# A change to a kernel

A Trainium2 kernel in raw Bass. Each change is traced through the code before it is run; then its result is given, and at the end why.

## The inputs

From the reference program:

~~~python
kernel_name = 'mk_prb_d1_jaxref_r4_3e92ba'
~~~

The reference program's inputs, by name, type and shape:

~~~text
L0_attn_u: float32 [16, 1024, 256]
L0_attn_in_proj_w: float32 [1156, 256]
L0_attn_conv_w: float32 [640, 4]
L0_attn_conv_b: float32 [640]
L0_attn_dt_bias: float32 [4]
L0_attn_A_log: float32 [4]
L0_attn_D: float32 [4]
L0_attn_x_norm_w: float32 [256]
L0_attn_x_norm_b: float32 [256]
L0_attn_rms_w: float32 [512]
L0_attn_out_proj_w: float32 [256, 512]
L0_ffn_w_gate: float32 [704, 256]
L0_ffn_w_up: float32 [704, 256]
L0_ffn_w_down: float32 [256, 704]
~~~

## The kernel

This version passes the check below. Parts that the changes do not touch are left out, as marked.

~~~python
from contextlib import ExitStack
import concourse.bass as bass
from concourse import mybir
F32 = mybir.dt.float32
U32 = mybir.dt.uint32
ALU = mybir.AluOpType
ACT = mybir.ActivationFunctionType
AX = mybir.AxisListType
P = 128
TILES = 4
BLOCK = P * TILES
HALVES = 2
TAPS = 4
# ... lines 14 to 24 left out
    def plus(self, n):
        return Place(self.seq, self.off + n)
class Signal:
    def __init__(self, sem, per, unit=1):
        self.sem, self.per, self.unit = sem, per, unit
        self.credit = per * unit
    def at(self, place, n=None):
        n = self.per - 1 if n is None else n
        return self.sem, place.count(self.per * self.unit, (self.per + n + 1) * self.unit)
class Banks:
    def __init__(self, filled, setup, jobs):
        self.filled_sem = filled
        self.slot, self.per = {}, [0] * len(filled)
        self.order = [[name for name, b in jobs if b == bank] for bank in range(len(filled))]
        self.read_by = {}
        for name, bank in jobs:
            self.slot[name] = (bank, self.per[bank])
            self.per[bank] += 1
        ahead = [name for name, _ in jobs if name[0] == "next"]
        self.before = list(self.per)
        self.setup = []
        for bank in setup:
            self.setup.append((bank, self.before[bank]))
# ... lines 48 to 52 left out
    def filled(self, place, *name):
        b, i = self.slot[name]
        return self.filled_sem[b], place.count(self.per[b], self.before[b] + i + 1)
# ... lines 56 to 62 left out
def build(nc, u, in_proj_w, conv_w, conv_b, dt_bias, A_log, D_skip, x_norm_w, x_norm_b, rms_w,
          out_proj_w, w_gate, w_up, w_down, out):
    SEQS, LEN, DIM = u.shape
    INNER = out_proj_w.shape[1]
    HEADS = A_log.shape[0]
    FF = w_gate.shape[0]
    CONV = conv_w.shape[0]
    STATE = (CONV - INNER) // 2
    KT = DIM // P
    ZT = INNER // P
    XT = CONV // P
    assert LEN == HALVES * BLOCK and INNER == HEADS * P and HEADS == ZT and 2 * STATE == P
    MT = ZT + XT + 1
# ... lines 76 to 83 left out
    with ExitStack() as ctx:
# ... lines 85 to 88 left out
        win_t = sb("win_t", [P, KT, DT0 + HEADS])
        wgu_t = sb("wgu_t", [P, KT, 2 * FF])
        wdown_t = sb("wdown_t", [P, FT, DIM])
        wout_t = sb("wout_t", [P, ZT, DIM])
        ident = sb("ident", [P, P])
        upto = sb("upto", [P, P])
        after = sb("after", [P, P])
# ... lines 96 to 101 left out
        cw = sb("cw", [P, XT, TAPS])
        cb = sb("cb", [P, XT])
        d_bc = sb("d_bc", [P, HEADS])
# ... lines 105 to 123 left out
        u2n = sb("u2n", [P, TILES, DIM])
# ... lines 125 to 128 left out
        u2t = sb("u2t", [P, KT, BLOCK])
        xqt = sb("xqt", [P, KT, BLOCK])
        dtr = sb("dtr", [P, TILES * HEADS])
        dtn = sb("dtn", [P, TILES * HEADS])
        dte = sb("dte", [P, TILES * HEADS])
        dtw = sb("dtw", [P, TILES * HEADS])
        dtl = sb("dtl", [P, TILES * HEADS])
# ... lines 136 to 142 left out
        zs = arena[:, 3 * part:3 * part + ZT * BLOCK].rearrange("p (m i) -> p m i", m=ZT)
        xraw = sb("xraw", [P, HALVES, XT, TAPS - 1 + BLOCK])
        xc = sb("xc", [P, XT, BLOCK])
        ct = sb("ct", [STATE, BLOCK])
        xd = sb("xd", [P, ZT, BLOCK])
# ... lines 148 to 152 left out
        state = sb("state", [STATE, 2, HEADS, P])
        kept = sb("kept", [STATE, HEADS, P])
        g = sb("g", [P, 2, HEADS, P])
        gsq = sb("gsq", [P, 2, HEADS, P])
        rq = sb("rq", [P, 2])
        rg = sb("rg", [P, 2])
        sg = sb("sg", [P, FF])
        hv = sb("hv", [P, 2, FF])
        he = sb("he", [P, 2, FF])
        hs = sb("hs", [P, 2, HB])
        hrs = sb("hrs", [P, 2, HB])
# ... lines 164 to 197 stand in the diff
        a_down = a_up + FT * DIM
        a_end = a_down + 2 * FF
        raw_in = arena[:, a_in:a_out].rearrange("p (m d) -> p m d", m=MT)
        raw_out = arena[:, a_out:a_gate].rearrange("p (m d) -> p m d", m=2)
        raw_gate = arena[:, a_gate:a_up].rearrange("p (m d) -> p m d", m=FT)
        raw_up = arena[:, a_up:a_down].rearrange("p (m d) -> p m d", m=FT)
# ... lines 204 to 206 left out
        assert a_end <= 4 * part and max(a_end - a_gate, MT * DIM) <= HALVES * XT * (TAPS - 1 + BLOCK)
        moves = []
        for k in range(KT):
            for m0 in range(0, MT, 4):
                ms = range(m0, min(m0 + 4, MT))
                n = (min(m0 * P + 4 * P, DT0 + HEADS)) - m0 * P
                moves.append(([raw_in[:, m, k * P:(k + 1) * P] for m in ms], n, P,
                              win_t[:, k, m0 * P:m0 * P + n]))
            for raw, c0 in ((raw_gate, 0), (raw_up, FF)):
                for m0 in range(0, FT, 4):
                    ms = range(m0, min(m0 + 4, FT))
                    n = min(m0 * P + 4 * P, FF) - m0 * P
                    moves.append(([raw[:, m, k * P:(k + 1) * P] for m in ms], n, P,
                                  wgu_t[:, k, c0 + m0 * P:c0 + m0 * P + n]))
        for k0 in range(0, ZT, 2):
            moves.append(([raw_out[:, m, k * P:(k + 1) * P] for k in (k0, k0 + 1) for m in range(2)],
                          2 * DIM, P, wout_t[:, k0:k0 + 2, :].rearrange("p k d -> p (k d)")))
        for k0 in range(0, FT, 1):
            w = P if k0 < FT - 1 else FR
            moves.append(([raw_down[:, m, k0 * P:k0 * P + w] for m in range(2)], DIM, w,
                          wdown_t[0:w, k0, :]))
        bank = Banks([sem(f"bank{b}_filled") for b in range(8)],
                     [n % 8 for n in range(len(moves) + 1)], jobs)
# ... lines 230 to 250 left out
        u2n_done = signal("u2n_done", 1)
# ... lines 252 to 259 left out
        minus_abs_done = signal("minus_abs_done", 1)
        one_plus_done = signal("one_plus_done", 1)
# ... lines 262 to 264 left out
        tap_done = signal("tap_done", XT * (TAPS - 1))
# ... lines 266 to 279 left out
        yd_done = signal("yd_done", TILES)
        g_done = signal("g_done", TILES)
        state_done = signal("state_done", TILES)
        xc_round = signal("xc_round", 1)
        u2t_done = signal("u2t_done", KT)
        xqt_done = signal("xqt_done", KT)
        dte_done = signal("dte_done", 1)
        dtl_done = signal("dtl_done", 1)
# ... lines 288 to 291 left out
        zs_done = signal("zs_done", ZT)
        xc_done = signal("xc_done", XT)
        xd_done = signal("xd_done", ZT)
# ... lines 295 to 297 left out
        gsq_done = signal("gsq_done", TILES)
# ... lines 299 to 301 left out
        xq_done = signal("xq_done", 1)
# ... lines 303 to 311 left out
        bank.read_by = {("dt",): (dtr_done, 0, 0)}
        for n, m in enumerate(x_order):
            bank.read_by["x", m] = (tap3_done, 0, n)
        for m in range(ZT):
            bank.read_by["z", m] = (zs_done, 0, m)
        for k in range(KT):
            bank.read_by["next", "u", k] = (u2t_done, 1, k)
            bank.read_by["next", "q", k] = (xqt_done, 1, k)
        for t in range(TILES):
            for j in range(2):
                bank.read_by["gate", t, j] = (sg_done, 0, 2 * t + j)
                bank.read_by["up", t, j] = (h_done, 0, 2 * t + j)
                bank.read_by["ht", t, j] = (ht_done, 0, 2 * t + j)
            for name, by in (("seg", decay_done), ("cum", carry_done), ("xtok", xdt_done), ("score", bw_done),
                             ("sumsq", rq_done), ("out", out_done), ("y", yd_done), ("state", state_done)):
# ... lines 327 to 336 left out
        def _(sp):
# ... lines 338 to 349 left out
            def body(at, h, more):
                if more:
                    nxt = at.plus(1)
# ... lines 353 to 356 left out
                sp.wait_ge(*xc_done.at(at, 0))
# ... lines 358 to 360 left out
                sp.wait_ge(*bank.filled(at.plus(-1), "score", TILES - 1))
                sp.dma_start(ct[:, :], xc[STATE:P, XT - 1, :]).then_inc(c_moved.sem, 16)
# ... lines 363 to 368 left out
        def _(pe):
# ... lines 370 to 373 left out
            for n, (srcs, width, rows, dst) in enumerate(moves):
# ... lines 375 to 377 left out
                for q, src in enumerate(srcs):
# ... lines 379 to 386 left out
            def turn(at, name, source, ready):
                for k in range(KT):
                    pe.wait_ge(*ready.at(at))
                    pe.wait_ge(*bank.emptied(at.plus(-1), "next", name, k))
                    for t in range(TILES):
                        mm = nc.tensor.transpose(banks[bank.of("next", name, k)][:, t * P:(t + 1) * P],
                                                 source[:, t, k * P:(k + 1) * P], ident[:, :])
                    mm.then_inc(bank.filled_sem[bank.of("next", name, k)], 1)
            def in_proj(at, name, col, m):
                b = bank.of(name, m)
                pe.wait_ge(*bank.emptied(at, name, m))
                for k in range(KT):
                    mm = nc.tensor.matmul(banks[b][:, :], win_t[:, k, col:col + P], u2t[:, k, :],
                                          start=(k == 0), stop=(k == KT - 1))
                mm.then_inc(bank.filled_sem[b], 1)
            def ffn_up(at, t):
                for j in range(2):
                    for name, c0 in (("gate", j * FH), ("up", FF + j * FH)):
                        b = bank.of(name, t, j)
                        pe.wait_ge(*bank.emptied(at, name, t, j))
                        for k in range(KT):
                            mm = nc.tensor.matmul(banks[b][:, 0:FH], xqt[:, k, t * P:(t + 1) * P],
                                                  wgu_t[:, k, c0:c0 + FH], start=(k == 0), stop=(k == KT - 1))
                        mm.then_inc(bank.filled_sem[b], 1)
            xv3 = xv[:, :].rearrange("p (t d) -> p t d", t=TILES)
            turn(start, "u", u2n, u2n_done)
            turn(start, "q", xv3, xq_done)
            def body(at, h, more):
                pe.wait_ge(*u2t_done.at(at))
                pe.wait_ge(*bank.emptied(at, "dt"))
                for t in range(TILES):
                    for k in range(KT):
                        mm = nc.tensor.matmul(banks[bank.of("dt")][:, t * HEADS:(t + 1) * HEADS],
                                              u2t[:, k, t * P:(t + 1) * P], win_t[:, k, DT0:DT0 + HEADS],
                                              start=(k == 0), stop=(k == KT - 1))
# ... lines 422 to 429 stand in the diff
                    b = bank.of("seg", t)
                    pe.wait_ge(*bank.emptied(at, "seg", t))
                    nc.tensor.matmul(banks[b][:, :], after[:, :], rows, start=True, stop=True).then_inc(bank.filled_sem[b], 1)
# ... lines 433 to 438 stand in the diff
                    cols = slice(t * P, (t + 1) * P)
                    b = bank.of("xtok", t)
                    pe.wait_ge(*xc_done.at(at))
                    pe.wait_ge(*bank.emptied(at, "xtok", t))
                    for m in range(ZT):
                        mm = nc.tensor.transpose(banks[b][:, m * P:(m + 1) * P], xc[:, m, cols], ident[:, :])
                    mm.then_inc(bank.filled_sem[b], 1)
                    b = bank.of("score", t)
                    pe.wait_ge(*c_moved.at(at))
                    pe.wait_ge(*bank.emptied(at, "score", t))
                    nc.tensor.transpose(banks[b][:, 0:P], xc[:, XT - 1, cols], ident[:, :])
                    nc.tensor.matmul(banks[b][:, P:2 * P], xc[0:STATE, XT - 1, cols], ct[:, cols],
                                     start=True, stop=True).then_inc(bank.filled_sem[b], 1)
                def scan_out(t):
# ... lines 453 to 460 left out
                    for m in range(HEADS):
                        mm = nc.tensor.matmul(banks[b][:, m * P:(m + 1) * P], xdt[:, t % 2, m], att[:, t % 2, m],
                                              start=True, stop=first)
                        if not first:
                            mm = nc.tensor.matmul(banks[b][:, m * P:(m + 1) * P], state[:, t % 2, m], ce[:, t % 2, m],
                                                  start=False, stop=True)
                    mm.then_inc(bank.filled_sem[b], 1)
                    b = bank.of("state", t)
                    pe.wait_ge(*bw_done.at(at, t))
                    pe.wait_ge(*bank.emptied(at, "state", t))
# ... lines 471 to 474 left out
                def h_turn(t):
                    pe.wait_ge(*hq_done.at(at, t))
                    for part_, ks in ((0, range(0, 4)), (1, range(4, FT))):
                        b = bank.of("ht", t, part_)
                        pe.wait_ge(*bank.emptied(at, "ht", t, part_))
                        for q, k in enumerate(ks):
                            w = P if k < FT - 1 else FR
                            mm = nc.tensor.transpose(banks[b][0:w, q * P:(q + 1) * P],
                                                     hv[:, t % 2, k * P:k * P + w], ident[:, :])
                        mm.then_inc(bank.filled_sem[b], 1)
                def output(t):
                    b = bank.of("sumsq", t)
                    pe.wait_ge(*gsq_done.at(at, t))
                    pe.wait_ge(*bank.emptied(at, "sumsq", t))
                    for m in range(ZT):
                        mm = nc.tensor.matmul(banks[b][:, 0:1], gsq[:, t % 2, m], ones[:, 0:1],
                                              start=(m == 0), stop=(m == ZT - 1))
                    mm.then_inc(bank.filled_sem[b], 1)
                    b = bank.of("out", t)
                    pe.wait_ge(*bank.emptied(at, "out", t))
                    for m in range(ZT):
                        nc.tensor.matmul(banks[b][:, 0:DIM], g[:, t % 2, m], wout_t[:, m, :],
                                         start=(m == 0), stop=(m == ZT - 1))
                    pe.wait_ge(*ht_done.at(at, 2 * t + 1))
                    for k in range(FT):
                        w = P if k < FT - 1 else FR
# ... lines 501 to 518 stand in the diff
        def _(act):
            for s in (xc_round, u2t_done, xqt_done, dte_done, dtl_done, xraw_done, tap3_done, decay_done, carry_done, zs_done,
                      xc_done, xd_done, sg_done, hc_done, ht_done, gsq_done):
                act.sem_inc(s.sem, s.credit)
            for dst, src in ((xw_bc, x_norm_w), (xb_bc, x_norm_b), (rw_bc, rms_w), (d_bc, D_skip), (a_bc, A_log)):
                act.dma_start(dst[:, :], src.unsqueeze(0).broadcast_to((P, src.shape[0]))).then_inc(params_in, 16)
# ... lines 525 to 529 left out
            act.activation(a_bc[:, :], a_bc[:, :], ACT.Exp).then_inc(a_exp, 1)
            for n, (srcs, width, rows, dst) in enumerate(moves):
                if n % 2:
                    act.wait_ge(*bank.setup_filled(n))
                    act.activation(dst, banks[bank.setup[n][0]][0:rows, 0:width], ACT.Copy).then_inc(moved[1], 1)
            def turned(at, name, dst, done, guard):
                for k in range(KT):
                    b = bank.of("next", name, k)
                    act.wait_ge(*bank.filled(at.plus(-1), "next", name, k))
                    if guard is not None:
                        act.wait_ge(*guard)
                    act.activation(dst[:, k, :], banks[b][:, :], ACT.Copy).then_inc(done.sem, 1)
            def x_round(at):
                act.wait_ge(*xe_done.at(at))
                act.activation(xe[:, :], xe[:, :], ACT.Relu, bias=round_bias[:, 0:1], scale=ROUND).then_inc(xc_round.sem, 1)
            def gates(at, t):
                for j in range(2):
                    b = bank.of("gate", t, j)
                    act.wait_ge(*bank.filled(at, "gate", t, j))
                    act.wait_ge(*(h_done.at(at, 2 * t - 2 + j) if t else h_done.at(at.plus(-1), 2 * TILES - 2 + j)))
                    act.activation(sg[:, j * FH:(j + 1) * FH], banks[b][:, 0:FH], ACT.Silu).then_inc(sg_done.sem, 1)
            act.wait_ge(consts_done, 4)
            x_round(start)
            turned(start, "u", u2t, u2t_done, None)
            turned(start, "q", xqt, xqt_done, None)
            def h_round(at, t):
# ... lines 556 to 565 stand in the diff
                    act.activation(xraw[:, 1, :, 0:TAPS - 1], xraw[:, 0, :, BLOCK:], ACT.Copy).then_inc(halo_done, 1)
                for n, m in enumerate(x_order):
                    b = bank.of("x", m)
                    act.wait_ge(*bank.filled(at, "x", m))
                    if n == 0:
                        act.wait_ge(*tap_done.at(at.plus(-1)))
                        act.wait_ge(*bank.filled(at.plus(-1), "score", TILES - 1))
                        act.wait_ge(*c_moved.at(at.plus(-1)))
                        act.wait_ge(*xd_done.at(at.plus(-1)))
                    act.activation(xraw[:, h, m, TAPS - 1:], banks[b][:, :], ACT.Identity,
# ... lines 576 to 581 stand in the diff
                    if t == 0:
                        act.wait_ge(*att_done.at(at.plus(-1)))
                        act.wait_ge(*bw_done.at(at.plus(-1)))
                        act.wait_ge(*ce_done.at(at.plus(-1)))
                        act.wait_ge(*kept_done.at(at.plus(-1)))
                    act.activation(decay[:, t].rearrange("p h i -> p (h i)"), banks[b][:, :], ACT.Exp).then_inc(decay_done.sem, 1)
# ... lines 588 to 614 stand in the diff
                        if t < 2:
                            act.wait_ge(*bank.filled(at.plus(-1), "out", TILES - 2 + t))
                        else:
                            act.wait_ge(*bank.filled(at, "out", t - 2))
                        c0 = (k0 - 4 * part_) * P
                        ins = act.activation(ht[0:rows, t % 2, k0:k1].rearrange("p k i -> p (k i)"),
                                             banks[b][0:rows, c0:c0 + (k1 - k0) * P], ACT.Copy)
                        if k1 != FT - 1:
# ... lines 623 to 638 stand in the diff
            for s in (rstd1_done, rstd2_done, xv_done, xq_done, da_done, da_upto_done, att_done, ce_done,
                      kept_done, hq_done, hv_done, rg_done):
                pool.sem_inc(s.sem, s.credit)
            pool.memset(raw_in[:, MT - 1], 0.0)
            pool.memset(raw_gate[:, FT - 1], 0.0)
            pool.memset(raw_up[:, FT - 1], 0.0).then_inc(zeros_done, 1)
# ... lines 645 to 660 left out
            def roots(at):
                pool.wait_ge(*mv_done.at(at))
                pool.tensor_tensor(rstd1[:, :], ve[:, :], minus_half[:, 0:TILES], ALU.pow).then_inc(rstd1_done.sem, 1)
                pool.wait_ge(*var2_done.at(at))
                pool.tensor_tensor(rstd2[:, :], ve2[:, :], minus_half[:, 0:TILES], ALU.pow).then_inc(rstd2_done.sem, 1)
            def spread(x, n):
                return x.unsqueeze(2).broadcast_to((P, n, FP4))
            def x_over_scale(at):
                pool.wait_ge(*xscale_done.at(at))
                pool.wait_ge(*bank.filled(at.plus(-2), "next", "q", KT - 1))
                pool.tensor_tensor(xv[:, :].rearrange("p (b e) -> p b e", e=FP4),
                                   xn[:, :, :].rearrange("p t (b e) -> p (t b) e", e=FP4),
                                   spread(xrs[:, :], TILES * WB), ALU.mult).then_inc(xv_done.sem, 1)
            def x_times_scale(at):
                pool.wait_ge(*xround_done.at(at))
                v = xv[:, :].rearrange("p (b e) -> p b e", e=FP4)
                pool.tensor_tensor(v, v, spread(xs[:, :], TILES * WB), ALU.mult).then_inc(xq_done.sem, 1)
            roots(start)
# ... lines 679 to 687 left out
            def h_times_scale(at, t):
                pool.wait_ge(*hround_done.at(at, t))
                v = hv[:, t % 2].rearrange("p (b e) -> p b e", e=FP4)
                pool.tensor_tensor(v, v, spread(hs[:, t % 2], HB), ALU.mult).then_inc(hq_done.sem, 1)
            def rms_root(at, t):
                pool.wait_ge(*rq_done.at(at, t))
                pool.tensor_tensor(rg[:, t % 2:t % 2 + 1], rq[:, t % 2:t % 2 + 1], minus_half[:, 0:1],
                                   ALU.pow).then_inc(rg_done.sem, 1)
            def body(at, h, more):
                pool.wait_ge(*dt_done.at(at))
                pool.tensor_tensor(da[:, :, :], dts[:, :, :], a_bc[:, :].unsqueeze(1).broadcast_to((P, TILES, HEADS)),
                                   ALU.mult).then_inc(da_done.sem, 1)
                pool.wait_ge(*da_done.at(at))
                for t in range(TILES):
                    if t == 0:
# ... lines 703 to 709 stand in the diff
                    if t < 2:
                        pool.wait_ge(*bank.filled(at.plus(-1), "state", TILES - 2 + t))
                    else:
                        pool.wait_ge(*bank.filled(at, "state", t - 2))
                    pool.tensor_tensor(att[:, t % 2], decay[:, t], scm[:, t % 2].unsqueeze(1).broadcast_to((P, HEADS, P)),
                                       ALU.mult).then_inc(att_done.sem, 1)
                    pool.wait_ge(*carry_done.at(at, t))
                    pool.wait_ge(*c_moved.at(at))
# ... lines 718 to 723 stand in the diff
                                           carry[:, t, :, P - 1:P].broadcast_to((STATE, HEADS, P)),
# ... lines 725 to 743 stand in the diff
        def _(dve):
            for s in (stats_done, mv_done, var2_done, rstd12_done, xn_done, u2n_done, xamax_done, xs_done, xrs_done,
                      xscale_done, xe_done, xt_done, xround_done, dtr_done, minus_abs_done, one_plus_done, lost_done, dt_rest_done, dt_done, tap_done, h_done, hamax_done, hs_done, hrs_done,
                      hscale_done, he_done, htm_done, hround_done, xdt_done, scm_done, bw_done, rq_done, mix_done,
                      out_done, yd_done, g_done, state_done):
# ... lines 749 to 789 left out
            link(dve.memset(xraw[:, 0, :, 0:TAPS - 1], 0.0))
            tap3 = cw[:, :, TAPS - 1]
            link(dve.tensor_tensor(bias_tap[:, :], bias[:, ZT:ZT + XT], tap3, ALU.mult))
# ... lines 793 to 799 left out
            for n, (srcs, width, rows, dst) in enumerate(moves):
# ... lines 801 to 806 left out
            def norm_stats(at, h):
                dve.wait_ge(*loaded.at(at))
                for t in range(TILES):
                    dve.bn_stats(stats[:, t], u_in[:, h, t]).then_inc(stats_done.sem, 1)
                dve.wait_ge(*stats_done.at(at))
                dve.sem_inc(waited, 1)
                for t in range(TILES):
                    mm = dve.bn_aggr(mv[:, t], stats[:, t])
                mm.then_inc(rstd12_done.sem, 1)
                dve.wait_ge(*rstd12_done.at(at, 0))
                dve.tensor_scalar(ve[:, :], mv[:, :, 1], EPS, None, ALU.add).then_inc(mv_done.sem, 1)
            def norm_second(at):
                dve.wait_ge(*rstd1_done.at(at))
                dve.tensor_tensor(ve2[:, :], mv[:, :, 1], rstd1[:, :], ALU.mult).then_inc(xt_done.sem, 1)
                dve.wait_ge(*xt_done.at(at, 0))
                dve.tensor_tensor(ve2[:, :], ve2[:, :], rstd1[:, :], ALU.mult).then_inc(xt_done.sem, 1)
                dve.wait_ge(*xt_done.at(at, 1))
                dve.tensor_scalar(ve2[:, :], ve2[:, :], EPS, None, ALU.add).then_inc(var2_done.sem, 1)
            def norm_apply(at, h):
                dve.wait_ge(*xv_done.at(at.plus(-1)))
                for t in range(TILES):
                    ins = dve.tensor_scalar(xn[:, t], u_in[:, h, t], mv[:, t, 0:1], rstd1[:, t:t + 1], ALU.subtract, ALU.mult)
                ins.then_inc(xn_done.sem, 1)
                dve.wait_ge(*rstd2_done.at(at))
                dve.wait_ge(*xn_done.at(at))
                for t in range(TILES):
                    if t == 0 and h is not None:
                        pass
                    ins = dve.tensor_scalar(u2n[:, t], xn[:, t], rstd2[:, t:t + 1], None, ALU.mult)
                ins.then_inc(u2n_done.sem, 1)
            def x_scales(at):
                dve.tensor_reduce(xs[:, :], xn[:, :, :].rearrange("p t (b e) -> p (t b) e", e=FP4), AX.X, ALU.max,
                                  apply_absolute_value=True).then_inc(xamax_done.sem, 1)
                dve.wait_ge(*xamax_done.at(at))
                dve.tensor_scalar(xs[:, :], xs[:, :], SIXTH, 1e-12, ALU.mult, ALU.max).then_inc(xs_done.sem, 1)
                dve.wait_ge(*xs_done.at(at))
                dve.reciprocal(xrs[:, :], xs[:, :]).then_inc(xrs_done.sem, 1)
                dve.wait_ge(*xrs_done.at(at))
                dve.tensor_scalar(xrs[:, :], xrs[:, :], JUST_BELOW, None, ALU.mult).then_inc(xscale_done.sem, 1)
            def x_exponent(at):
                dve.wait_ge(*xv_done.at(at))
                dve.tensor_scalar(xe[:, :].bitcast(U32), xv[:, :].bitcast(U32), EXPONENT, None,
                                  ALU.bitwise_and).then_inc(xe_done.sem, 1)
# ... lines 850 to 856 left out
            norm_stats(start, 0)
            norm_second(start)
            norm_apply(start, 0)
            x_scales(start)
            x_exponent(start)
            x_to_grid(start)
            def h_make(at, t):
                for j in range(2):
                    b = bank.of("up", t, j)
                    dve.wait_ge(*bank.filled(at, "up", t, j))
                    dve.wait_ge(*sg_done.at(at, 2 * t + j))
                    if j == 0:
                        if t < 2:
                            dve.wait_ge(*bank.filled(at.plus(-1), "ht", TILES - 2 + t, 1))
                        else:
                            dve.wait_ge(*bank.filled(at, "ht", t - 2, 1))
# ... lines 873 to 883 left out
            def h_exponent(at, t):
                dve.wait_ge(*hv_done.at(at, t))
                dve.tensor_scalar(he[:, t % 2].bitcast(U32), hv[:, t % 2].bitcast(U32), EXPONENT, None,
                                  ALU.bitwise_and).then_inc(he_done.sem, 1)
            def h_to_grid(at, t):
                dve.wait_ge(*hc_done.at(at, t))
                dve.scalar_tensor_tensor(out=hv[:, t % 2], in0=he[:, t % 2], scalar=ROUND, in1=hv[:, t % 2], op0=ALU.add,
                                         op1=ALU.add).then_inc(htm_done.sem, 1)
                dve.wait_ge(*htm_done.at(at, t))
                dve.scalar_tensor_tensor(out=hv[:, t % 2], in0=he[:, t % 2], scalar=ROUND, in1=hv[:, t % 2], op0=ALU.add,
                                         op1=ALU.subtract, reverse1=True).then_inc(hround_done.sem, 1)
            def body(at, h, more):
                nxt = at.plus(1)
                dve.wait_ge(*bank.filled(at, "dt"))
# ... lines 898 to 901 left out
                dve.scalar_tensor_tensor(out=dtn[:, :], in0=dtr[:, :], scalar=-1.0, in1=dtr[:, :], op0=ALU.mult,
                                         op1=ALU.min).then_inc(minus_abs_done.sem, 1)
                dve.wait_ge(*dte_done.at(at))
                dve.tensor_scalar(dtw[:, :], dte[:, :], 1.0, None, ALU.add).then_inc(one_plus_done.sem, 1)
                dve.wait_ge(*one_plus_done.at(at))
                dve.scalar_tensor_tensor(out=dtn[:, :], in0=dtw[:, :], scalar=-1.0, in1=dte[:, :], op0=ALU.add,
                                         op1=ALU.subtract).then_inc(lost_done.sem, 1)
                dve.wait_ge(*lost_done.at(at))
                dve.scalar_tensor_tensor(out=dtr[:, :], in0=dtr[:, :], scalar=0.0, in1=dtn[:, :], op0=ALU.max,
                                         op1=ALU.subtract).then_inc(dt_rest_done.sem, 1)
                dve.wait_ge(*dt_rest_done.at(at))
                dve.wait_ge(*dtl_done.at(at))
                dve.wait_ge(*da_done.at(at.plus(-1)))
                dve.tensor_tensor(dts[:, :, :].rearrange("p t h -> p (t h)"), dtr[:, :], dtl[:, :], ALU.add).then_inc(dt_done.sem, 1)
                if h:
                    dve.wait_ge(halo_done, at.seq + 1)
                for n, m in enumerate(x_order):
                    dve.wait_ge(*xraw_done.at(at, n))
                    dve.wait_ge(*tap3_done.at(at, n))
                    for j in range(TAPS - 1):
# ... lines 922 to 930 stand in the diff
                        dve.wait_ge(*bank.filled(at.plus(-1), "state", TILES - 2 + t))
                    else:
                        dve.wait_ge(*bank.filled(at, "state", t - 2))
                    dve.tensor_tensor(xdt[:, t % 2], banks[b][:, :].rearrange("p (h i) -> p h i", h=HEADS),
                                      dts[:, t].unsqueeze(2).broadcast_to((P, HEADS, P)), ALU.mult).then_inc(xdt_done.sem, 1)
                    b2 = bank.of("score", t)
                    dve.wait_ge(*bank.filled(at, "score", t))
                    dve.tensor_tensor(scm[:, t % 2], banks[b2][:, P:2 * P], upto[:, :], ALU.mult).then_inc(scm_done.sem, 1)
# ... lines 939 to 963 stand in the diff
                    dve.wait_ge(*zs_done.at(at))
                    if t < 2:
                        dve.wait_ge(*bank.filled(at.plus(-1), "out", TILES - 2 + t))
                        dve.wait_ge(*gsq_done.at(at.plus(-1), TILES - 2 + t))
                    else:
                        dve.wait_ge(*bank.filled(at, "out", t - 2))
                        dve.wait_ge(*gsq_done.at(at, t - 2))
                    dve.tensor_tensor(g[:, t % 2], banks[b][:, :].rearrange("p (h i) -> p h i", h=HEADS),
# ... lines 972 to 977 stand in the diff
                    dve.wait_ge(*kept_done.at(at, t))
                    if h == 0 and t == 0:
# ... lines 980 to 985 stand in the diff
                b = bank.of("sumsq", t)
                dve.wait_ge(*bank.filled(at, "sumsq", t))
                dve.tensor_scalar(rq[:, t % 2:t % 2 + 1], banks[b][:, 0:1], 1.0 / INNER, EPS, ALU.mult,
                                  ALU.add).then_inc(rq_done.sem, 1)
            def output(at, h, t):
                b = bank.of("out", t)
                dve.wait_ge(*bank.filled(at, "out", t))
                dve.wait_ge(*rg_done.at(at, t))
                if t == 0:
                    dve.wait_ge(*stored.at(at.plus(-1)))
                dve.scalar_tensor_tensor(out=o_sb[:, h, t], in0=banks[b][:, 0:DIM], scalar=rg[:, t % 2:t % 2 + 1],
                                         in1=u_in[:, h, t], op0=ALU.mult, op1=ALU.add).then_inc(mix_done.sem, 1)
                dve.wait_ge(*mix_done.at(at, t))
                dve.tensor_tensor(o_sb[:, h, t], o_sb[:, h, t], banks[b][:, DIM:2 * DIM], ALU.add).then_inc(out_done.sem, 1)
# ... lines 1000 to 1002 left out
def kernel(**inputs):
# ... lines 1004 to 1009 left out
    for name in _NAMES:
        a = _np.ascontiguousarray(inputs[name])
        arrays[f"in_{name}"] = a
        args.append(nc.dram_tensor(f"in_{name}", a.shape, _mybir.dt.from_np(a.dtype), kind="ExternalInput").ap())
    shape = inputs["L0_attn_u"].shape
    args.append(nc.dram_tensor("out_0", shape, _mybir.dt.from_np(_np.dtype("float32")), kind="ExternalOutput").ap())
# ... lines 1016 to 1018 left out
~~~

## The check

Each version is built for the chip and then run in the instruction-level simulator with its race detector on. The run must end, and the outputs must be finite and agree with the reference within bounds. A version can fail by a data race, a semaphore race, a deadlock, NaN or inf, wrong values, a read of memory that it has not written, or a refusal by the build. The simulator fills memory that was never written with NaN and refuses most reads of bytes that still belong to an earlier tile.

## Change 1, to the kernel above

~~~diff
--- before.py
+++ after.py
@@ -164,34 +164,46 @@
         ht = sb("ht", [P, 2, FT, P])
         o_sb = sb("o_sb", [P, 2, TILES, DIM])
         banks = [ctx.enter_context(nc.psum_tensor(f"bank{b}", [P, 512], F32)) for b in range(8)]
-        jobs, wide = [], [0]
-        def w_job(*name):
-            jobs.append((name, wide[0] % 2))
-            wide[0] += 1
-        w_job("dt")
+        jobs = []
+        def job(*name):
+            jobs.append((name, len(jobs) % 8))
+        def ffn_jobs(t):
+            for j in range(2):
+                job("gate", t, j)
+                job("up", t, j)
+        job("dt")
         x_order = [XT - 1] + list(range(ZT))
         for m in x_order:
-            w_job("x", m)
+            job("x", m)
         for t in range(TILES):
-            w_job("seg", t)
-            w_job("cum", t)
+            job("seg", t)
+            job("cum", t)
+        ffn_jobs(0)
         for m in range(ZT):
-            w_job("z", m)
-        for k in range(KT):
-            w_job("next", "u", k)
-        for k in range(KT):
-            w_job("next", "q", k)
+            job("z", m)
+        job("xtok", 0)
+        job("score", 0)
         for t in range(TILES):
-            for j in range(2):
-                jobs.append((("gate", t, j), 2 + 2 * j))
-                jobs.append((("up", t, j), 3 + 2 * j))
-        for t in range(TILES + 1):
-            if t < TILES:
-                jobs += [(("xtok", t), 6), (("score", t), 7)]
+            if t < TILES - 1:
+                ffn_jobs(t + 1)
+            if t == TILES - 2:
+                for k in range(KT):
+                    job("next", "u", k)
+            if t == TILES - 1:
+                for k in range(KT):
+                    job("next", "q", k)
+            job("ht", t, 0)
+            job("ht", t, 1)
+            if t < TILES - 1:
+                job("xtok", t + 1)
+                job("score", t + 1)
+            job("y", t)
+            job("state", t)
             if t:
-                jobs += [(("sumsq", t - 1), 6), (("out", t - 1), 7)]
-            if t < TILES:
-                jobs += [(("ht", t, 0), 6), (("ht", t, 1), 7), (("y", t), 6), (("state", t), 7)]
+                job("sumsq", t - 1)
+                job("out", t - 1)
+        job("sumsq", TILES - 1)
+        job("out", TILES - 1)
         a_in, a_out = 0, MT * DIM
         a_gate = a_out + 2 * INNER
         a_up = a_gate + FT * DIM
@@ -422,8 +434,6 @@
                 mm.then_inc(bank.filled_sem[bank.of("dt")], 1)
                 for m in x_order:
                     in_proj(at, "x", (ZT + m) * P, m)
-                pe.wait_ge(*xqt_done.at(at))
-                ffn_up(at, 0)
                 for t in range(TILES):
                     pe.wait_ge(*da_upto_done.at(at, t))
                     rows = da_upto[:, t].rearrange("p h i -> p (h i)")
@@ -433,6 +443,8 @@
                     b = bank.of("cum", t)
                     pe.wait_ge(*bank.emptied(at, "cum", t))
                     nc.tensor.matmul(banks[b][0:STATE, :], ones[:, 0:STATE], rows, start=True, stop=True).then_inc(bank.filled_sem[b], 1)
+                pe.wait_ge(*xqt_done.at(at))
+                ffn_up(at, 0)
                 for m in range(ZT):
                     in_proj(at, "z", m * P, m)
                 def scan_in(t):
@@ -501,18 +513,20 @@
                         mm = nc.tensor.matmul(banks[b][:, DIM:2 * DIM], ht[0:w, t % 2, k, :], wdown_t[0:w, k, :],
                                               start=(k == 0), stop=(k == FT - 1))
                     mm.then_inc(bank.filled_sem[b], 1)
-                for t in range(TILES):
-                    scan_in(t)
+                scan_in(0)
+                for t in range(TILES):
                     if t < TILES - 1:
                         ffn_up(at, t + 1)
+                    if t == TILES - 2 and more:
+                        turn(at.plus(1), "u", u2n, u2n_done)
+                    if t == TILES - 1 and more:
+                        turn(at.plus(1), "q", xv3, xq_done)
+                    h_turn(t)
+                    if t < TILES - 1:
+                        scan_in(t + 1)
+                    scan_out(t)
                     if t:
                         output(t - 1)
-                    h_turn(t)
-                    scan_out(t)
-                    if t == 2 and more:
-                        turn(at.plus(1), "u", u2n, u2n_done)
-                if more:
-                    turn(at.plus(1), "q", xv3, xq_done)
                 output(TILES - 1)
             blocks(pe, body)
         @blk.scalar
@@ -556,10 +570,6 @@
                 act.wait_ge(*he_done.at(at, t))
                 act.activation(he[:, t % 2], he[:, t % 2], ACT.Relu, bias=round_bias[:, 0:1], scale=ROUND).then_inc(hc_done.sem, 1)
             def body(at, h, more):
-                act.wait_ge(*minus_abs_done.at(at))
-                act.activation(dte[:, :], dtn[:, :], ACT.Exp).then_inc(dte_done.sem, 1)
-                act.wait_ge(*one_plus_done.at(at))
-                act.activation(dtl[:, :], dtw[:, :], ACT.Ln).then_inc(dtl_done.sem, 1)
                 if h:
                     act.wait_ge(*xraw_done.at(at.plus(-1)))
                     act.wait_ge(*tap_done.at(at.plus(-1)))
@@ -576,6 +586,12 @@
                                    bias=bias[:, ZT + m:ZT + m + 1]).then_inc(xraw_done.sem, 1)
                     act.activation(xc[:, m, :], banks[b][:, :], ACT.Identity, bias=bias_tap[:, m:m + 1],
                                    scale=cw[:, m, TAPS - 1:TAPS]).then_inc(tap3_done.sem, 1)
+                    if n == 0:
+                        act.wait_ge(*minus_abs_done.at(at))
+                        act.activation(dte[:, :], dtn[:, :], ACT.Exp).then_inc(dte_done.sem, 1)
+                    if n == 1:
+                        act.wait_ge(*one_plus_done.at(at))
+                        act.activation(dtl[:, :], dtw[:, :], ACT.Ln).then_inc(dtl_done.sem, 1)
                 for t in range(TILES):
                     b = bank.of("seg", t)
                     act.wait_ge(*bank.filled(at, "seg", t))
@@ -588,27 +604,39 @@
                     b = bank.of("cum", t)
                     act.wait_ge(*bank.filled(at, "cum", t))
                     act.activation(carry[:, t].rearrange("p h i -> p (h i)"), banks[b][0:STATE, :], ACT.Exp).then_inc(carry_done.sem, 1)
+                for n, m in enumerate(x_order):
+                    act.wait_ge(*tap_done.at(at, (TAPS - 1) * (n + 1) - 1))
+                    act.activation(xc[:, m, :], xc[:, m, :], ACT.Silu).then_inc(xc_done.sem, 1)
+                gates(at, 0)
+                for m in range(ZT):
+                    if m == 0:
+                        act.wait_ge(*yd_done.at(at.plus(-1)))
+                    act.wait_ge(*xc_done.at(at, m + 1))
+                    act.activation(xd[:, m, :], xc[:, m, :], ACT.Copy, scale=d_bc[:, m:m + 1]).then_inc(xd_done.sem, 1)
                 for m in range(ZT):
                     b = bank.of("z", m)
                     act.wait_ge(*bank.filled(at, "z", m))
                     if m == 0:
                         act.wait_ge(*g_done.at(at.plus(-1)))
                     act.activation(zs[:, m, :], banks[b][:, :], ACT.Silu, bias=bias[:, m:m + 1]).then_inc(zs_done.sem, 1)
-                gates(at, 0)
-                for n, m in enumerate(x_order):
-                    act.wait_ge(*tap_done.at(at, (TAPS - 1) * (n + 1) - 1))
-                    act.activation(xc[:, m, :], xc[:, m, :], ACT.Silu).then_inc(xc_done.sem, 1)
-                for m in range(ZT):
-                    if m == 0:
-                        act.wait_ge(*yd_done.at(at.plus(-1)))
-                    act.wait_ge(*xc_done.at(at, m + 1))
-                    act.activation(xd[:, m, :], xc[:, m, :], ACT.Copy, scale=d_bc[:, m:m + 1]).then_inc(xd_done.sem, 1)
-                h_round(at, 0)
+                    if m == 1:
+                        h_round(at, 0)
+                def square(t):
+                    act.wait_ge(*g_done.at(at, t))
+                    if t < 2:
+                        act.wait_ge(*bank.filled(at.plus(-1), "sumsq", TILES - 2 + t))
+                    else:
+                        act.wait_ge(*bank.filled(at, "sumsq", t - 2))
+                    act.activation(gsq[:, t % 2], g[:, t % 2], ACT.Square).then_inc(gsq_done.sem, 1)
                 for t in range(TILES):
                     if t < TILES - 1:
                         gates(at, t + 1)
-                    if t == 1 and more:
+                    if t == 0 and more:
                         x_round(at.plus(1))
+                    if t == TILES - 2 and more:
+                        turned(at.plus(1), "u", u2t, u2t_done, bank.filled(at, "z", ZT - 1))
+                    if t == TILES - 1 and more:
+                        turned(at.plus(1), "q", xqt, xqt_done, bank.filled(at, "up", TILES - 1, 1))
                     for part_, k0, k1, rows in ((0, 0, 4, P), (1, 4, FT - 1, P), (1, FT - 1, FT, FR)):
                         b = bank.of("ht", t, part_)
                         act.wait_ge(*bank.filled(at, "ht", t, part_))
@@ -623,16 +651,7 @@
                             ins.then_inc(ht_done.sem, 1)
                     if t < TILES - 1:
                         h_round(at, t + 1)
-                    act.wait_ge(*g_done.at(at, t))
-                    if t < 2:
-                        act.wait_ge(*bank.filled(at.plus(-1), "sumsq", TILES - 2 + t))
-                    else:
-                        act.wait_ge(*bank.filled(at, "sumsq", t - 2))
-                    act.activation(gsq[:, t % 2], g[:, t % 2], ACT.Square).then_inc(gsq_done.sem, 1)
-                    if t == 2 and more:
-                        turned(at.plus(1), "u", u2t, u2t_done, bank.filled(at, "z", ZT - 1))
-                if more:
-                    turned(at.plus(1), "q", xqt, xqt_done, bank.filled(at, "up", TILES - 1, 1))
+                    square(t)
             blocks(act, body)
         @blk.gpsimd
         def _(pool):
@@ -703,7 +722,12 @@
                         pool.wait_ge(*bank.filled(at.plus(-1), "cum", TILES - 1))
                     pool.tensor_tensor(da_upto[:, t], upto[:, :].unsqueeze(1).broadcast_to((P, HEADS, P)),
                                        da[:, t].unsqueeze(2).broadcast_to((P, HEADS, P)), ALU.mult).then_inc(da_upto_done.sem, 1)
+                if more:
+                    roots(at.plus(1))
                 h_over_scale(at, 0)
+                if more:
+                    x_over_scale(at.plus(1))
+                h_times_scale(at, 0)
                 for t in range(TILES):
                     pool.wait_ge(*scm_done.at(at, t))
                     pool.wait_ge(*decay_done.at(at, t))
@@ -718,6 +742,8 @@
                     pool.tensor_tensor(ce[:, t % 2], carry[:, t],
                                        ct[:, t * P:(t + 1) * P].unsqueeze(1).broadcast_to((STATE, HEADS, P)),
                                        ALU.mult).then_inc(ce_done.sem, 1)
+                    if t:
+                        h_times_scale(at, t)
                     if h or t:
                         pool.wait_ge(*state_done.at(*((at, t - 1) if t else (at.plus(-1), TILES - 1))))
                         pool.tensor_tensor(kept[:, :, :], state[:, t % 2],
@@ -725,19 +751,13 @@
                                            ALU.mult).then_inc(kept_done.sem, 1)
                     else:
                         pool.sem_inc(kept_done.sem, 1)
-                    h_times_scale(at, t)
                     if t < TILES - 1:
                         h_over_scale(at, t + 1)
-                    if t:
-                        rms_root(at, t - 1)
-                    if more and t == 0:
-                        roots(at.plus(1))
-                    if more and t == 1:
-                        pass
-                    if more and t == 0:
-                        x_over_scale(at.plus(1))
-                    if more and t == 2:
+                    if t == 1 and more:
                         x_times_scale(at.plus(1))
+                    if t > 1:
+                        rms_root(at, t - 2)
+                rms_root(at, TILES - 2)
                 rms_root(at, TILES - 1)
             blocks(pool, body)
         @blk.vector
@@ -922,9 +942,18 @@
                         dve.scalar_tensor_tensor(out=xc[:, m, :], in0=xraw[:, h, m, j:j + BLOCK], scalar=cw[:, m, j:j + 1],
                                                  in1=xc[:, m, :], op0=ALU.mult, op1=ALU.add).then_inc(tap_done.sem, 1)
                         dve.wait_ge(*tap_done.at(at, (TAPS - 1) * n + j))
+                if more:
+                    norm_stats(nxt, (h + 1) % 2)
+                    norm_second(nxt)
+                    dve.wait_ge(*bank.filled(at.plus(-1), "next", "u", KT - 1))
+                    norm_apply(nxt, (h + 1) % 2)
+                    x_scales(nxt)
                 h_make(at, 0)
                 h_exponent(at, 0)
-                for t in range(TILES):
+                if more:
+                    x_exponent(nxt)
+                h_to_grid(at, 0)
+                def scan_operands(t):
                     b = bank.of("xtok", t)
                     dve.wait_ge(*bank.filled(at, "xtok", t))
                     if t < 2:
@@ -939,25 +968,14 @@
                     dve.wait_ge(*decay_done.at(at, t))
                     dve.tensor_tensor(bw[:, t % 2], banks[b2][:, 0:STATE].unsqueeze(1).broadcast_to((P, HEADS, STATE)),
                                       decay[:, t, :, P - 1:P].broadcast_to((P, HEADS, STATE)), ALU.mult).then_inc(bw_done.sem, 1)
-                    h_to_grid(at, t)
+                scan_operands(0)
+                for t in range(TILES):
                     if t < TILES - 1:
                         h_make(at, t + 1)
-                    if t:
-                        self_rms(dve, at, t - 1)
-                    if more and t == 0:
-                        norm_stats(nxt, (h + 1) % 2)
-                        norm_second(nxt)
-                        dve.wait_ge(*bank.filled(at.plus(-1), "next", "u", KT - 1))
-                        norm_apply(nxt, (h + 1) % 2)
-                        x_scales(nxt)
-                    if more and t == 1:
-                        x_exponent(nxt)
-                    if more and t == 2:
+                        h_exponent(at, t + 1)
+                        scan_operands(t + 1)
+                    if t == 0 and more:
                         x_to_grid(nxt)
-                    if t < TILES - 1:
-                        h_exponent(at, t + 1)
-                    if t:
-                        output(at, h, t - 1)
                     b = bank.of("y", t)
                     dve.wait_ge(*bank.filled(at, "y", t))
                     dve.wait_ge(*xd_done.at(at))
@@ -972,6 +990,8 @@
                                       xd[:, :, t * P:(t + 1) * P], ALU.add).then_inc(yd_done.sem, 1)
                     dve.wait_ge(*yd_done.at(at, t))
                     dve.tensor_tensor(g[:, t % 2], g[:, t % 2], zs[:, :, t * P:(t + 1) * P], ALU.mult).then_inc(g_done.sem, 1)
+                    if t < TILES - 1:
+                        h_to_grid(at, t + 1)
                     b = bank.of("state", t)
                     dve.wait_ge(*bank.filled(at, "state", t))
                     psum = banks[b][0:STATE, :].rearrange("p (h i) -> p h i", h=HEADS)
@@ -980,6 +1000,9 @@
                         dve.tensor_copy(state[:, (t + 1) % 2], psum).then_inc(state_done.sem, 1)
                     else:
                         dve.tensor_tensor(state[:, (t + 1) % 2], psum, kept[:, :, :], ALU.add).then_inc(state_done.sem, 1)
+                    if t:
+                        self_rms(dve, at, t - 1)
+                        output(at, h, t - 1)
                 self_rms(dve, at, TILES - 1)
                 output(at, h, TILES - 1)
             def self_rms(dve, at, t):
~~~

### Trace

1. The hunks, in order.
 - Job table: banks 0-1, 2-5 and 6-7 become one round robin over eight banks. The "next" jobs move from the end of their banks to the middle.
 - PE: `ffn_up(at, 0)` follows seg/cum. The loop becomes ffn_up, turn, h_turn, scan_in(t+1), scan_out, output(t-1).
 - ACT: the dte/dtl activations move between the x evacuations. The xc Silu, gates, xd and z order changes. `h_round(at, 0)` sits after z 1. `square` and `turned` move.
 - Pool: roots, x_over_scale and `h_times_scale(at, 0)` move ahead of the loop. `rms_root(at, t - 2)` replaces `rms_root(at, t - 1)`.
 - DVE: next-block norms come before the loop, and `scan_operands(t + 1)` runs ahead. h_to_grid follows g. self_rms and output(t-1) move to the end of each trip.

2. Shapes. A bank holds 512 columns and `(h i)` fills it, so HEADS = ZT = 4. 2*STATE = 128, so CONV = 640 and XT = 5. `DIM:2 * DIM` fits a bank; with DIM = 256, KT = 2. No SBUF buffer is added.

3. Does PE issue each bank's jobs in table order? The table numbers dt 0, x 1-5, seg/cum 6-13, ffn0 14-17, z 18-21, xtok0/score0 22-23. Trip 0 is 24-33, trip 1 is 34-45, trip 2 is 46-59, trip 3 is 60-67, and the last pair is 68-69. The new PE loop issues ffn_up(t+1), turn, h_turn(t), scan_in(t+1), y/state(t), sumsq/out(t-1), which is the same sequence. While `more` is true, the order agrees.

4. ACT softplus placement. After x 4, ACT waits for minus_abs_done. DVE raises it after bank "dt" is filled, and PE fills dt before x. After x 0, ACT waits for one_plus_done, which needs only dte_done, already issued by ACT. DVE then proceeds to the taps, which need xraw_done and tap3_done from the ACT loop. This closes.

5. Before the loop. DVE's norm_second waits for rstd1_done, from Pool's `roots(at.plus(1))`. Pool reaches it after da_upto, which needs dt_done and seg/cum progress, none of it behind this DVE point. `x_exponent(nxt)` needs xv_done, from `x_over_scale(at.plus(1))`, which follows `h_over_scale(at, 0)`. DVE has by then run `h_make(at, 0)`. `h_to_grid(at, 0)` needs hc_done from `h_round(at, 0)`, after z 1. These close.

6. DVE trips by hand.
 - t=0: h_make(1), h_exponent(1), scan_operands(1), x_to_grid, y 0, g 0, h_to_grid(1), state 0.
 - t=1: h_make(2), h_exponent(2), scan_operands(2), y 1, g 1, h_to_grid(2), state 1, self_rms(0), `output(at, h, t - 1)` = output(0).
 - t=2: h_make(3) and so on.

 output(0) contains `dve.wait_ge(*rg_done.at(at, t))` with t=0. The startup credit on rg_done covers only the block before, so a fresh increment from `rms_root(at, 0)` is needed.

7. Pool trips by hand.
 - t=0: att 0, ce 0, kept 0, h_over_scale(1).
 - t=1: att 1, ce 1, h_times_scale(1), kept 1, h_over_scale(2), x_times_scale.
 - t=2: att 2, ce 2, h_times_scale(2), kept 2, then `h_over_scale(at, t + 1)` = h_over_scale(3), and only then `if t > 1: rms_root(at, t - 2)` = rms_root(0).

 Can Pool reach rms_root(0) while DVE stands in output(0)? scm_done 2 comes from scan_operands(2), which has run. hround_done 2 comes from h_to_grid(2), also run. state_done 1 has been raised. h_over_scale(3) is the remaining obstacle.

8. What h_over_scale(3) needs. Its body (lines 679-687) is left out, as is the scale part of h_make. Printed lines give the shape. hscale_done is in DVE's credit list, hv_done in Pool's. The twin x_over_scale begins with `pool.wait_ge(*xscale_done.at(at))`. The value for tile 3 is h(3) times its inverse block scale. DVE makes both from bank "up" 3, in `h_make(at, t + 1)` at DVE trip t=2. A correct h_over_scale(3) must therefore wait for DVE's trip 2.

9. The cycle follows. DVE trip 1 waits in output(0) for rg_done 0. Pool raises that only after h_over_scale(3). That waits for h_make(3), which is behind output(0) in DVE's program. VectorE's queue is strict FIFO in the Trainium skill's PSUM page, and Pool likewise runs its own stream in program order, so neither engine can skip ahead. The removed Pool line `rms_root(at, t - 1)` at t=1 would have stood before h_over_scale(3). Every schedule stops here, in block 0.

10. Remaining place: the fill counts. Bank 2 holds x1, seg2, z0, a gate, a gate, y1, next u0, sumsq1, sumsq2, so per = 9 and next u0 has i = 6. `filled` is `place.count(self.per[b], self.before[b] + i + 1)`. Thus the startup wait for next u0 is before - 2, while block 0's first fill is before + 1. Only one PE increment separates these in the printed code (the turn itself makes the count just below before + 1). The wait for u0 can then be met before its transposes, leaving ACT's read unordered with PE. The crediting lines are left out, so this rests on block 0 counts being exact. It is a possible startup race.

11. Last block: with `more` false, PE skips turn, yet sumsq1 on bank 2 still has i = 7. Its wait is above what PE produces: PE's own wait before filling sumsq1 is for the read of next u0, which ACT skips too. That is a second hang, independent of step 9.

12. Weighing: the Pool/DVE cycle over rg_done and h_over_scale(3) would stop block 0 on every schedule, and the skipped "next" slots would stop the final block as well. The startup read of bank 2 could be reported as a data race earlier, but it leans on unseen credit lines, and ACT also reaches it late, behind x_round(start). The forecast is a hang.

Verdict before the run: it deadlocks (chance of passing: 4 in 100).

### Result

The version failed with a data race.

~~~text
PsumBankConflict: PSUM bank conflict (core 0): Activation READ(bank2) and the earlier PE WRITE(bank2) both use PSUM bank 2, partitions 0-31, and nothing orders them: the earlier instruction is PE instruction #69 and engine Activation is only synchronized with PE instructions through #65.
Prior Instruction I-252 :  PE Matmult out=[dt.float32@bank2_set+384:[[512, 128], [1, 128]]] in=[dt.float32@ident_set:[[128, 128], [1, 128]], dt.float32@u2n_set+768:[[1024, 128], [1, 128]]] start_tensor_calc=True stop_tensor_calc=True is_transpose=True tile_size=(128, 128) tile_position=(0, 0)  update:S[bank2_filled]++1
Current Instruction I-1820 : ACT Activation wait:S[bank2_filled]>=11 out=[dt.float32@u2t_set:[[1024, 128], [1, 512]]] in=[dt.float32@bank2_set:[[512, 128], [1, 512]], 0, 1, 0] func=ActivationFunctionType.Copy  update:S[u2t_done]++1
~~~

## Trying a fix

Step 10 found it: u0's startup wait in bank 2, I-1820's bank2_filled>=11, is below the count of 13 that I-252, PE #69, makes. "next" must be each bank's last job, which also cures step 11. Step 9's cycle needs rms_root before h_over_scale.

~~~diff
--- before.py
+++ after.py
@@ -165,7 +165,14 @@
         o_sb = sb("o_sb", [P, 2, TILES, DIM])
         banks = [ctx.enter_context(nc.psum_tensor(f"bank{b}", [P, 512], F32)) for b in range(8)]
-        jobs = []
+        jobs, ring = [], list(range(8))
         def job(*name):
-            jobs.append((name, len(jobs) % 8))
+            if name[0] == "next":
+                b = 2 + name[2]
+                if b in ring:
+                    ring.remove(b)
+            else:
+                b = ring.pop(0)
+                ring.append(b)
+            jobs.append((name, b))
         def ffn_jobs(t):
             for j in range(2):
@@ -752,10 +759,10 @@
                     else:
                         pool.sem_inc(kept_done.sem, 1)
+                    if t > 1:
+                        rms_root(at, t - 2)
                     if t < TILES - 1:
                         h_over_scale(at, t + 1)
                     if t == 1 and more:
                         x_times_scale(at.plus(1))
-                    if t > 1:
-                        rms_root(at, t - 2)
                 rms_root(at, TILES - 2)
                 rms_root(at, TILES - 1)
~~~

Banks 2 and 3 now end with next u and next q, so startup counts are exact and the last block skips only trailing jobs. The other late jobs rotate over banks 4, 5, 6, 7, 0, 1 in PE order. Pool raises rg_done 0 before it needs h_make(3). A hand walk of all four trips finds no cycle. Remaining risk: left-out guards, such as the one on ct, that the earlier order of work may have satisfied only by accident. Chance of passing: 72 in 100.

The patched version passed the check.

The run confirms the two hunks together and neither alone; the patched version was not run on a chip. It cures the fault: Activation's startup wait now needs u0's own fill. The count of 13 and "startup counts are exact" rest partly on left-out lines. `"next" must be each bank's last job` is too wide: it concerns only the banks that hold such jobs, 2 to 5 in change 1 and 2 and 3 in the patch. Given up: the eight-bank rotation after u0, now six banks.

## Why change 1 failed

`filled` takes `per` off at `plus(-1)`, so a startup wait is right only for "next" jobs that stand last in their bank. In the kernel before the change they closed banks 0 and 1, which protected these lines.

A chip would be exposed too. The Trainium skill's PSUM page says hardware does not arbitrate such access; it raises a collision error and reads go wrong. How often the timing hits it was not run.

The trace in hindsight. Step 10 reached the place and the right value, `before` - 2, but step 12 set it aside, partly because Activation "reaches it late, behind x_round(start)". Lateness is not order. `x_round` waits for `xe_done`, raised by DVE; nothing printed there waits for PE's transposes.

Step 10's "Only one PE increment separates these" counts the turn alone. From `before` - 2 to `before` + 1 is three, and the count before the turn, `before` - 1, already satisfies the wait. Step 10 also puts x1 in bank 2: `x_order` begins with XT - 1, so job 2 is x0, which changes no count.

The hang of step 9 is likely real but was not run. The patched version lacks it, since `rms_root(at, t - 2)` now precedes `h_over_scale(at, t + 1)`. The last-block hang of step 11 is likely real too, and was not run. The patched version removes it, as only another "next" job follows a "next" job in banks 2 and 3. Both lie after startup, so the race is met first.

To carry over. When jobs filled one block ahead move within a bank's list, recompute their startup wait and the last block's counts: each job placed behind them leaves that startup wait one further below the count that their own fill makes. An engine that usually arrives late is not thereby ordered.
